# A change to a kernel

A Trainium2 kernel in raw Bass. Each change is traced through the code before it is run; then its result is given, and at the end why.

## The inputs

From the reference program:

~~~python
kernel_name = 'mk_decoder_postln_d1_seqx_r8_07e46f'
~~~

The reference program's inputs, by name, type and shape:

~~~text
x: float32 [4, 256, 256]
ctx_1024: float32 [4, 256, 128]
L0_attn_w_qkv: float32 [6144, 256]
L0_attn_w_o: float32 [256, 2048]
L0_xattn_Wq: float32 [128, 128]
L0_xattn_bq: float32 [128]
L0_xattn_Wk: float32 [128, 128]
L0_xattn_bk: float32 [128]
L0_ffn_weight: float32 [256, 256]
L0_ffn_gate_w: float32 [8, 256]
L0_ffn_A_w: float32 [8, 16, 256]
L0_ffn_B_w: float32 [8, 256, 16]
~~~

## The kernel

This version passes the check below. Parts that the changes do not touch are left out, as marked.

~~~python
from contextlib import ExitStack
import concourse.bass as bass
from concourse import mybir
F32 = mybir.dt.float32
F32R = mybir.dt.float32r
ALU = mybir.AluOpType
ACT = mybir.ActivationFunctionType
AX = mybir.AxisListType
P = 128
BATCH, SEQ, DM = 4, 256, 256
HEADS, HD, WINDOW = 16, 128, 64
CTX = 128
EXPERTS, RANK = 8, 16
LORA_ALPHA = 16.0
EPS = 1e-5
SCALE = float(HD) ** -0.5
TOK = BATCH * SEQ
KT = DM // P
TILES = TOK // P
GROUPS = HEADS // 2
SLOTS = 4
HALVES = BATCH // 2
PASS = GROUPS * 2 // SLOTS
UNITS = HALVES * PASS * SLOTS
LAST_IT = HALVES * PASS - 1
PAIR = 2 * SEQ
S0 = SEQ // 2
S1 = SEQ - WINDOW
SW = S0 + S1
FW = DM + EXPERTS + EXPERTS * RANK
PIECE = 512
QK_H0, QK_H1, WV, WO = range(4)
LOADED = 16
def build(nc, x_nat, x_T, ctx_T, w_qk, w_v, w_o, cross_wT, ffn_T, lora_bT,
          rope_cos, rope_sin, score_mask, identity, below, out):
    ctx = ExitStack()
    with ctx:
        def sb(name, shape, dt=F32):
            return ctx.enter_context(nc.sbuf_tensor(name, shape, dt))
        def bank(name):
            return ctx.enter_context(nc.psum_tensor(name, [P, 512], F32))
        def sem(name):
            return ctx.enter_context(nc.semaphore(name))
# ... lines 44 to 89 left out
        before = sb("before", [P, TILES, EXPERTS, 2, EXPERTS])
# ... lines 91 to 99 left out
        def x1_T(part):
            i, n = part
            return energy[:, i // 2 % 2, :, i % 2 * P:(i % 2 + n) * P]
        def x2_T(part):
            i, n = part
            return energy[:, 2 + i // 2 % 2, :, i % 2 * P:(i % 2 + n) * P]
        def ff(part):
            i, n = part
            return ff_sb[:, i // 2 % 2, i % 2:i % 2 + n, :]
        def lora_t(part):
            i, n = part
            return lora[:, 0, i // 2 % 2, i % 2 * P:(i % 2 + n) * P].rearrange("p (m n) -> p m n", n=P)
        def lora_tT(part):
            i, n = part
            return lora[:, 1, i // 2 % 2, i % 2 * P:(i % 2 + n) * P]
        def rows(part):
            i, n = part
            return acc[:, i:i + n, :]
        def residual_in_bank(part):
            return part[0] >= 4
        def end(part):
            return part[0] + part[1]
# ... lines 122 to 134 left out
        ctx_in = [sem(f"ctx_in{i}") for i in range(2)]
        xT_in, tab_in, ffn_in = (sem(n) for n in ("xT_in", "tab_in", "ffn_in"))
        piece_in = [sem(f"piece_in{i}") for i in range(4)]
        hi_done = [sem(f"hi_done{i}") for i in range(4)]
# ... lines 139 to 147 left out
        q_scaled, k_scaled, q_rotated, k_rotated = (
            sem(n) for n in ("q_scaled", "k_scaled", "q_rotated", "k_rotated"))
        scores_ready, masked_done, exp_done, rinv_done, probs_done = (
            sem(n) for n in ("scores_ready", "masked_done", "exp_done", "rinv_done", "probs_done"))
        t_ready, t_copied, o_ready = sem("t_ready"), sem("t_copied"), sem("o_ready")
        head_hi_done, head_done = sem("head_hi_done"), sem("head_done")
# ... lines 154 to 157 left out
        ln_rstd = [sem(f"ln_rstd{i}") for i in range(3)]
        x1_done, x1T_ready, x1T_copied = sem("x1_done"), sem("x1T_ready"), sem("x1T_copied")
        xm_ready, x2_summed, x2_done, x2T_ready, x2T_copied = (
            sem(n) for n in ("xm_ready", "x2_summed", "x2_done", "x2T_ready", "x2T_copied"))
        ff_ready, ff_copied, base_done, lmax_done, lexp_done, gate_step, lora_done = (
            sem(n) for n in ("ff_ready", "ff_copied", "base_done", "lmax_done", "lexp_done", "gate_step",
                             "lora_done"))
        lT_ready, lT_copied, f_ready, x3_summed, x3_done = (
            sem(n) for n in ("lT_ready", "lT_copied", "f_ready", "x3_summed", "x3_done"))
        out_done = sem("out_done")
        loop_half = [0]
        def back(it, slot, n):
            turns, slot = divmod(slot - n, SLOTS)
            return (it + turns if turns else it), slot
        def present(it, slot, n):
            return not isinstance(it, int) or 0 <= SLOTS * it + slot - n < UNITS
        def first(it):
            return isinstance(it, int) and it == 0
        def half_of(it):
            return it // PASS if isinstance(it, int) else loop_half[0]
        def group_of(it, slot):
            return it * 2 + (slot // 2 - GROUPS * half_of(it))
        def wait(eng, semaphore, it, slot, each, plus):
            value = it * (each * SLOTS) + (each * slot + plus)
            if not isinstance(value, int) or value > 0:
                eng.wait_ge(semaphore, value)
        def wait_piece(eng, semaphore, it, slot, each=1):
            eng.wait_ge(semaphore, it * (2 * each) + each * (slot // 2 + 1))
        def all_steps(eng, step):
            for slot in range(SLOTS):
                step(0, slot)
            loop_half[0] = 0
            with eng.Fori(1, PASS) as it:
                for slot in range(SLOTS):
                    step(it, slot)
            for slot in range(SLOTS):
                step(PASS, slot)
            loop_half[0] = 1
            with eng.Fori(PASS + 1, 2 * PASS - 1) as it:
                for slot in range(SLOTS):
                    step(it, slot)
            for slot in range(SLOTS):
                step(LAST_IT, slot)
        B0, B1 = (0, 2), (2, 2)
        T4, T5, T6, T7 = ((i, 1) for i in range(4, TILES))
        def first_of_second_half(it, slot):
            return isinstance(it, int) and it == PASS and slot == 0
        def last(it, slot, n):
            return isinstance(it, int) and it == LAST_IT and slot == n
        def staged(piece):
            if piece == WV:
                return stage[:, piece, :].rearrange("p (k n) -> p k n", k=KT)
            return stage[:, piece, :]
# ... lines 211 to 218 left out
        def _(sp):
# ... lines 220 to 228 left out
            load(QK_H0, 0, 0)
            sp.dma_start(cosT[:, :], rope_cos).then_inc(tab_in, 16)
            sp.dma_start(sinT[:, :], rope_sin).then_inc(tab_in, 16)
            load(QK_H1, 0, 0)
            load(WV, 0, 0)
            sp.dma_start(mask[:, :], score_mask).then_inc(tab_in, 16)
            sp.dma_start(ident[:, :], identity).then_inc(tab_in, 16)
            load(WO, 0, 0)
            sp.dma_start(acc[:, :, :], x_nat).then_inc(y_added, LOADED)
# ... lines 238 to 259 left out
            load(QK_H1, 2 * GROUPS - 1, GROUPS - 1)
            for part in (B0, B1, T4, T5, T6, T7):
                sp.wait_ge(x3_done, end(part))
                sp.dma_start(out[:, part[0]:end(part), :], rows(part)).then_inc(out_done, 16)
            sp.wait_ge(out_done, 16 * 6)
        @block.tensor
        def _(pe):
            def three_passes(dst, w, x, first, last):
                for n, (a, b) in enumerate(((0, 0), (0, 1), (1, 0))):
                    mm = pe.matmul(dst, w[a], x[b], start=first and n == 0, stop=last and n == 2)
                return mm
# ... lines 271 to 277 left out
            def q_project(it, slot):
                wait_piece(pe, lo_done[slot % 2], it, slot)
                wait(pe, q_scaled, it, slot, 1, 0)
                project(bank_q, 0, it, slot).then_inc(q_ready, 1)
            def k_project(it, slot):
                wait(pe, k_scaled, it, slot, 1, 0)
                project(bank_k, 1, it, slot).then_inc(k_ready, 1)
            def v_project(it, slot):
                if half_of(it) == 0:
                    wait_piece(pe, lo_done[WV], it, slot)
                if first(it):
                    wait(pe, v_copied, it, slot, 1, 0)
                else:
                    wait(pe, y_added, it, slot, 1, LOADED - 3)
                for m in range(2):
                    tok = half_of(it) * PAIR + (slot % 2) * SEQ + m * P
                    for k in range(KT):
                        rhs = [v[:, k, bass.ds(group_of(it, slot) * (2 * HD), 2 * HD)] for v in (v_hi, v_lo)]
                        mm = three_passes(bank_vy[:, m * 2 * HD:(m + 1) * 2 * HD],
                                          (x_hi[:, k, tok:tok + P], x_lo[:, k, tok:tok + P]),
                                          rhs, k == 0, k == KT - 1)
                mm.then_inc(v_ready, 1)
            def scores(it, slot):
                wait(pe, q_rotated, it, slot, 1, 1)
                wait(pe, k_rotated, it, slot, 1, 1)
                q, k = qr[:, slot % 2, :], kr[:, slot % 2, :]
                for b in range(2):
                    wait(pe, masked_done, it, slot, 2, b - 1)
                    o = b * SEQ
                    pe.matmul(bank_s[b][:, 0:S0], q[:, o:o + P], k[:, o:o + P], start=True, stop=True)
                    pe.matmul(bank_s[b][:, S0:SW], q[:, o + P:o + SEQ], k[:, o + WINDOW:o + SEQ],
                              start=True, stop=True).then_inc(scores_ready, 1)
            def transposes(it, slot):
                for b in range(2):
                    wait(pe, probs_done, it, slot, 2, b + 1)
                    wait(pe, t_copied, it, slot, 2, b - 1)
                    t, p = bank_t[b], probs[:, b, :]
                    pe.transpose(t[:, 0:P], p[:, 0:P], ident[:, :])
                    pe.transpose(t[:, P:P + WINDOW], p[0:WINDOW, P:2 * P], ident[0:WINDOW, 0:WINDOW])
                    pe.transpose(t[:, P + WINDOW:SW], p[:, 2 * P:3 * P], ident[:, :]).then_inc(t_ready, 1)
            def attend(it, slot):
                pair, j = divmod(slot, 2)
                wait(pe, head_done, it, slot, 1, 0)
                for b in range(2):
                    wait(pe, v_copied, it, 2 * pair, 1, b + 1)
                    wait(pe, t_copied, it, slot, 2, b + 1)
                    o = b * SEQ
                    v = vals[:, pair, b, :, j * HD:(j + 1) * HD]
                    pe.matmul(bank_o[:, o:o + P + WINDOW], v[:, 0, :], probs_T[:, b, 0:P + WINDOW],
                              start=True, stop=False, skip_group_check=True)
                    pe.matmul(bank_o[:, o + P:o + SEQ], v[:, 1, :], probs_T[:, b, P + WINDOW:SW],
                              start=False, stop=True, skip_group_check=True).then_inc(o_ready, 1)
            def add_residual(part, bank, stop):
                return pe.matmul(bank[:, 0:DM], ident[:, :], acc[:, part[0], :], start=False, stop=stop)
            def last_out_project(part):
                i = part[0]
                pe.wait_ge(head_done, UNITS)
                c = (i - 4) * P
                for j in range(2):
                    o = ((GROUPS - 1) * 2 + j) * DM
                    mm = three_passes(bank_y[i][:, 0:DM],
                                      (head_hi[:, 2 + j, c:c + P], head_lo[:, 2 + j, c:c + P]),
                                      [w[:, o:o + DM] for w in (o_hi, o_lo)], j == 0, False)
                pe.wait_ge(y_added, LOADED + UNITS - 5 + i // 2)
                add_residual(part, bank_y[i], True).then_inc(last_y_ready, 1)
            def out_project(it, slot):
                pair, b = divmod(slot, 2)
                if half_of(it) == 0:
                    wait_piece(pe, lo_done[WO], it, slot)
                wait(pe, head_done, it, 2 * pair, 1, 2)
                if present(it, slot, -3):
                    wait(pe, v_copied, *back(it, slot, -3), 1, 1)
                else:
                    wait(pe, y_added, it, slot, 1, LOADED)
                for m in range(2):
                    c = b * SEQ + m * P
                    for j in range(2):
                        rhs = [w[:, bass.ds(group_of(it, slot) * (2 * DM) + j * DM, DM)] for w in (o_hi, o_lo)]
                        mm = three_passes(bank_vy[:, m * DM:(m + 1) * DM],
                                          (head_hi[:, 2 * pair + j, c:c + P], head_lo[:, 2 * pair + j, c:c + P]),
                                          rhs, j == 0, j == 1)
                mm.then_inc(y_ready, 1)
            def step(it, slot):
                if last(it, slot, 2):
                    pe.wait_ge(x2_summed, end(B0))
                if first_of_second_half(it, slot):
                    pe.wait_ge(x_split, 2)
                q_project(it, slot)
                if last(it, slot, 2):
                    x2_transposes(B0)
                k_project(it, slot)
                if last(it, slot, 2):
                    pe.wait_ge(masked_done, 2 * (UNITS - 3))
                    feed_forward(B0)
                if first(it) and slot == 0:
                    cross_energy()
                if first(it) and slot == 1:
                    cross_transposes()
                if present(it, slot, 1):
                    v_project(*back(it, slot, 1))
                if last(it, slot, 1):
                    pe.wait_ge(x1T_copied, end(B0))
                if last(it, slot, 2):
                    pe.wait_ge(x2T_copied, end(B0))
                if last(it, slot, 3):
                    pe.wait_ge(x1T_copied, end(B1))
                    pe.wait_ge(lT_copied, end(B0))
                if present(it, slot, 2):
                    transposes(*back(it, slot, 2))
                if first(it) and slot == 1:
                    pe.wait_ge(mix_copied, BATCH)
                if last(it, slot, 2):
                    pe.wait_ge(ff_copied, end(B0))
                if present(it, slot, 1):
                    scores(*back(it, slot, 1))
                if last(it, slot, 1):
                    pe.wait_ge(q_scaled, UNITS - 2)
                    cross_mix(B0)
                if last(it, slot, 3):
                    pe.wait_ge(q_scaled, UNITS)
                    lora_add(B0)
                if present(it, slot, 2):
                    attend(*back(it, slot, 2))
                if present(it, slot, 4):
                    out_project(*back(it, slot, 4))
                if last(it, slot, 0):
                    x1_transposes(B0)
                if last(it, slot, 2):
                    x1_transposes(B1)
                    lora_transposes(B0)
            def cross_project():
                for n in range(4):
                    pe.wait_ge(ctx_in[n // 2], (32, 16)[n // 2])
                    w, o = (xq_w, xk_w)[n % 2], (n // 2) * PAIR
                    pe.matmul(proj_bank[n][:, :], w[:, :], ctx_sb[:, o:o + PAIR],
                              start=True, stop=True).then_inc(xproj_ready, 1)
            def cross_energy():
                pe.wait_ge(xproj_copied, 4)
                for b in range(BATCH):
                    for m in range(2):
                        o = b * SEQ
                        mm = pe.matmul(proj_bank[b][:, m * SEQ:(m + 1) * SEQ],
                                       xq_sb[:, o + m * P:o + (m + 1) * P], xk_sb[:, o:o + SEQ],
                                       start=True, stop=True)
                    mm.then_inc(energy_ready, 1)
            def cross_transposes():
                for b in range(BATCH):
                    pe.wait_ge(energy_done, b + 1)
                    for k in range(2):
                        for m in range(2):
                            c = k * SEQ + m * P
                            mm = pe.transpose(proj_bank[b][:, c:c + P], energy[:, b, m, k * P:(k + 1) * P],
                                              ident[:, :])
                    mm.then_inc(mix_ready, 1)
            def transpose_part(part, dst):
                i, n = part
                for k in range(KT):
                    for m in range(n):
                        c = (k * n + m) * P
                        mm = pe.transpose(dst[:, c:c + P], acc[:, i + m, k * P:(k + 1) * P], ident[:, :])
                return mm
            def x1_transposes(part):
                pe.wait_ge(x1_done, end(part))
                transpose_part(part, bank_x1T[part[0]]).then_inc(x1T_ready, part[1])
            def cross_mix(part):
                i, n = part
                pe.wait_ge(x1T_copied, end(part))
                for m in range(n):
                    for k in range(KT):
                        mm = pe.matmul(bank_xm[i][:, m * SEQ:(m + 1) * SEQ], x1_T(part)[:, k, m * P:(m + 1) * P],
                                       mix_T[:, i // 2, k, :], start=(k == 0),
                                       stop=(k == KT - 1 and not residual_in_bank(part)))
                if residual_in_bank(part):
                    mm = add_residual(part, bank_xm[i], True)
                mm.then_inc(xm_ready, n)
            def x2_transposes(part):
                pe.wait_ge(x2_done, end(part))
                transpose_part(part, bank_x2T[part[0]]).then_inc(x2T_ready, part[1])
            def feed_forward(part):
                i, n = part
                pe.wait_ge(x2T_copied, end(part))
                if part == B0:
                    pe.wait_ge(ffn_in, 48)
                for m in range(n):
                    for k in range(KT):
                        mm = pe.matmul(bank_ff[i][m][:, 0:FW], x2_T(part)[:, k, m * P:(m + 1) * P],
                                       ffn_w[:, k, :], start=(k == 0), stop=(k == KT - 1))
                    mm.then_inc(ff_ready, 1)
            def last_gates(part):
                pe.wait_ge(x2T_copied, end(part))
                for k in range(KT):
                    mm = pe.matmul(bank_x2T[part[0]][:, DM:FW], x2_T(part)[:, k, :], ffn_w[:, k, DM:FW],
                                   start=(k == 0), stop=(k == KT - 1))
                mm.then_inc(ff_ready, 1)
            def last_dense(part):
                for k in range(KT):
                    pe.matmul(bank_f[part[0]][:, 0:DM], x2_T(part)[:, k, :], ffn_w[:, k, 0:DM],
                              start=(k == 0), stop=False)
                add_residual(part, bank_f[part[0]], False)
            def lora_transposes(part):
                i, n = part
                pe.wait_ge(lora_done, end(part))
                for m in range(n):
                    mm = pe.transpose(bank_lT[i][:, m * P:(m + 1) * P], lora_t(part)[:, m, :], ident[:, :])
                mm.then_inc(lT_ready, n)
            def lora_add(part):
                i, n = part
                pe.wait_ge(lT_copied, end(part))
                for m in range(n):
                    mm = pe.matmul(bank_f[i][:, m * DM:(m + 1) * DM], lora_tT(part)[:, m * P:(m + 1) * P],
                                   lora_b[:, :], start=not residual_in_bank(part), stop=True)
                mm.then_inc(f_ready, n)
            cross_project()
            pe.wait_ge(x_split, 1)
            pe.wait_ge(tab_in, 64)
            all_steps(pe, step)
            scores(LAST_IT, 3)
            pe.wait_ge(x3_summed, end(B0))
            cross_mix(B1)
            transposes(LAST_IT, 2)
            v_project(LAST_IT, 3)
            attend(LAST_IT, 2)
            out_project(LAST_IT, 0)
            pe.wait_ge(k_scaled, UNITS)
            x2_transposes(B1)
            transposes(LAST_IT, 3)
            pe.wait_ge(masked_done, 2 * UNITS)
            feed_forward(B1)
            attend(LAST_IT, 3)
            out_project(LAST_IT, 1)
            last_out_project(T4)
            pe.wait_ge(ff_copied, end(B1))
            last_out_project(T5)
            lora_transposes(B1)
            last_out_project(T6)
            lora_add(B1)
            pe.wait_ge(y_added, LOADED + UNITS - 2)
            last_out_project(T7)
            x1_transposes(T4)
            x1_transposes(T5)
            cross_mix(T4)
            pe.wait_ge(x3_summed, end(B1))
            x1_transposes(T6)
            cross_mix(T5)
            x1_transposes(T7)
            cross_mix(T6)
            x2_transposes(T4)
            cross_mix(T7)
            last_gates(T4)
            last_dense(T4)
            x2_transposes(T5)
            last_gates(T5)
            last_dense(T5)
            x2_transposes(T6)
            last_gates(T6)
            lora_transposes(T4)
            lora_add(T4)
            last_dense(T6)
            x2_transposes(T7)
            last_gates(T7)
            lora_transposes(T5)
            lora_add(T5)
            last_dense(T7)
            for part in (T6, T7):
                lora_transposes(part)
                lora_add(part)
        @block.vector
        def _(dve):
            def q_scale(it, slot):
                rotate(it, slot, q_ready, q_rotated, bank_q, 0).then_inc(q_scaled, 1)
            def k_scale(it, slot):
                rotate(it, slot, k_ready, k_rotated, bank_k, 2).then_inc(k_scaled, 1)
            def rotate(it, slot, ready, rotated, src, n):
                wait(dve, ready, it, slot, 1, 1)
                wait(dve, rotated, it, slot, 1, 0)
                h = HD // 2
                dve.tensor_tensor(rope[:, n, :], src[:, :], cosT[:, :], ALU.mult)
                dve.tensor_tensor(rope[0:h, n + 1, :], src[h:HD, :], sinT[h:HD, :], ALU.mult)
                return dve.tensor_tensor(rope[h:HD, n + 1, :], src[0:h, :], sinT[0:h, :], ALU.mult)
            def mask_and_max(it, slot):
                for b in range(2):
                    wait(dve, scores_ready, it, slot, 2, b + 1)
                    wait(dve, exp_done, it, slot, 2, b - 1)
                    dve.memset(carrier[0:1, 2 * slot + b:2 * slot + b + 1], 0.0)
                    for t, (a, z) in enumerate(((0, S0), (S0, SW))):
                        last = dve.tensor_tensor_reduce(masked[:, b, a:z], bank_s[b][:, a:z], mask[:, a:z],
                                                        -SCALE, 3e38, ALU.add, ALU.min, nmin[:, b, t:t + 1])
                    last.then_inc(masked_done, 1)
            def normalise(it, slot):
                for b in range(2):
                    wait(dve, exp_done, it, slot, 2, b + 1)
                    dve.reciprocal(rinv[:, b, :], rsum[:, b, :]).then_inc(rinv_done, 1)
                    wait(dve, rinv_done, it, slot, 2, b + 1)
                    dve.tensor_scalar(probs[:, b, 0:S0], probs[:, b, 0:S0], rinv[:, b, 0:1], None, ALU.mult)
                    dve.tensor_scalar(probs[:, b, P + WINDOW:], probs[:, b, P + WINDOW:], rinv[:, b, 1:2],
                                      None, ALU.mult).then_inc(probs_done, 1)
            def head_low(it, slot):
                wait(dve, head_hi_done, it, slot, 1, 1)
                dve.tensor_tensor(head_lo[:, slot, :], bank_o[:, :], head_hi[:, slot, :].bitcast(F32),
                                  ALU.subtract).then_inc(head_done, 1)
            def add_output(it, slot):
                wait(dve, y_ready, it, slot, 1, 1)
                wait(dve, y_added, it, slot, 1, LOADED)
                sums = rows((4 * half_of(it) + 2 * (slot % 2), 2)).rearrange("p m n -> p (m n)")
                dve.tensor_tensor(sums, bank_vy[:, :], sums, ALU.add).then_inc(y_added, 1)
            def cross_max(b):
                dve.wait_ge(energy_ready, b + 1)
                dve.tensor_reduce(xmax[:, b, :], proj_bank[b][:, :].rearrange("p (m n) -> p m n", m=2),
                                  AX.X, ALU.max, negate=True).then_inc(xmax_done, 1)
            def cross_normalise(b):
                dve.wait_ge(xexp_done, b + 1)
                dve.reciprocal(xinv[:, b, :], xsum[:, b, :]).then_inc(xinv_done, 1)
                dve.wait_ge(xinv_done, b + 1)
                for m in range(2):
                    last = dve.tensor_scalar(energy[:, b, m, :], energy[:, b, m, :], xinv[:, b, m:m + 1],
                                             None, ALU.mult)
                last.then_inc(energy_done, 1)
            def split_x_first():
                dve.wait_ge(xT_in, 16)
                dve.tensor_copy(x_hi[:, :, 0:PAIR], x_first).then_inc(xhi_done, 1)
                dve.wait_ge(xhi_done, 1)
                dve.tensor_tensor(x_lo[:, :, 0:PAIR], x_first, x_hi[:, :, 0:PAIR].bitcast(F32),
                                  ALU.subtract).then_inc(x_split, 1)
            def step(it, slot):
                q_scale(it, slot)
                k_scale(it, slot)
                if last(it, slot, 0):
                    norm_sums(0, B0)
                if last(it, slot, 1):
                    norm_sums(0, B1)
                if first(it) and slot == 0:
                    for b in range(BATCH):
                        cross_max(b)
                    for b in range(BATCH):
                        cross_normalise(b)
                if last(it, slot, 2):
                    gating(B0)
                if present(it, slot, 1):
                    mask_and_max(*back(it, slot, 1))
                if last(it, slot, 0):
                    norm_apply(0, B0, x1_done)
                if present(it, slot, 1):
                    normalise(*back(it, slot, 1))
                if last(it, slot, 1):
                    ln2_sums(B0)
                if last(it, slot, 2):
                    norm_apply(0, B1, x1_done)
                if last(it, slot, 3):
                    ln3_sums(B0)
                if present(it, slot, 4):
                    add_output(*back(it, slot, 4))
                if last(it, slot, 1):
                    norm_apply(1, B0, x2_done)
                if present(it, slot, 2):
                    head_low(*back(it, slot, 2))
                if last(it, slot, 3):
                    norm_apply(2, B0, x3_done)
            counted = 0
            def summed(part, m):
                return bank_y[m][:, 0:DM] if residual_in_bank(part) else acc[:, m, :]
            def norm_sums(norm, part):
                nonlocal counted
                i, n = part
                for m in range(i, i + n):
                    dve.bn_stats(stats[:, m, :], summed(part, m)).then_inc(ln_stats, 1)
                counted += n
                dve.wait_ge(ln_stats, counted)
                for m in range(i, i + n):
                    last = dve.bn_aggr(moments[:, norm, m, :], stats[:, m, :])
                last.then_inc(ln_moments[norm], n)
            def norm_apply(norm, part, done):
                dve.wait_ge(ln_rstd[norm], end(part))
                for m in range(part[0], end(part)):
                    dve.tensor_scalar(acc[:, m, :], summed(part, m), moments[:, norm, m, 0:1],
                                      rstd[:, norm, m:m + 1], ALU.subtract, ALU.mult).then_inc(done, 1)
            def last_sums(norm, part, ready, value):
                dve.wait_ge(ready, value)
                norm_sums(norm, part)
            def ln2_sums(part):
                i, n = part
                dve.wait_ge(x1_done, end(part))
                dve.wait_ge(xm_ready, end(part))
                dve.tensor_tensor(rows(part), bank_xm[i][:, 0:n * DM].rearrange("p (m n) -> p m n", m=n),
                                  rows(part), ALU.add).then_inc(x2_summed, n)
                dve.wait_ge(x2_summed, end(part))
                norm_sums(1, part)
            gates = 0
            def counted_gate(instruction):
                nonlocal gates
                gates += 1
                instruction.then_inc(gate_step, 1)
                return gates
            def gating(part):
                (i, n), e8, z = part, EXPERTS, end(part)
                f = ff(part)
                logit = f[:, :, DM:DM + e8]
                dve.wait_ge(ff_copied, z)
                dve.tensor_reduce(nlmax[:, i:z], logit, AX.X, ALU.max, negate=True).then_inc(lmax_done, n)
                for t in range(i, z):
                    other = logit[:, t - i, :].unsqueeze(1).to_broadcast([P, e8, e8])
                    mine = logit[:, t - i, :].unsqueeze(2).to_broadcast([P, e8, e8])
                    larger, equal = before[:, t, :, 0, :], before[:, t, :, 1, :]
                    compared = counted_gate(dve.tensor_tensor(equal, other, mine, ALU.is_equal))
                    dve.tensor_tensor(larger, other, mine, ALU.is_gt)
                    dve.wait_ge(gate_step, compared)
                    made = counted_gate(dve.tensor_tensor(
                        equal, equal, tri[:, :].rearrange("p (e f) -> p e f", f=e8), ALU.mult))
                dve.wait_ge(gate_step, made)
                made = counted_gate(dve.tensor_reduce(
                    rank[:, i * e8:z * e8], before[:, i:z, :, :, :].rearrange("p m e t f -> p (m e) (t f)"),
                    AX.X, ALU.add))
                dve.wait_ge(lexp_done, z)
                dve.wait_ge(gate_step, made)
                for t in range(i, z):
                    made = counted_gate(dve.scalar_tensor_tensor(
                        chosen[:, t, :], rank[:, t * e8:(t + 1) * e8], 1.5, lexp[:, t, :], ALU.is_lt, ALU.mult,
                        accum_out=gsum[:, t:t + 1]))
                dve.wait_ge(gate_step, made)
                made = counted_gate(dve.reciprocal(ginv[:, i:z], gsum[:, i:z]))
                dve.wait_ge(gate_step, made)
                for t in range(i, z):
                    dve.scalar_tensor_tensor(lora_t(part)[:, t - i, :].rearrange("p (e r) -> p e r", e=e8),
                                             f[:, t - i, DM + e8:FW].rearrange("p (e r) -> p e r", e=e8),
                                             ginv[:, t:t + 1],
                                             chosen[:, t, :].unsqueeze(2).to_broadcast([P, e8, RANK]),
                                             ALU.mult, ALU.mult).then_inc(lora_done, 1)
            def ln3_sums(part):
                i, n = part
                dve.wait_ge(base_done, end(part))
                dve.wait_ge(f_ready, end(part))
                dve.tensor_tensor(rows(part), bank_f[i][:, 0:n * DM].rearrange("p (m n) -> p m n", m=n),
                                  rows(part), ALU.add).then_inc(x3_summed, n)
                dve.wait_ge(x3_summed, end(part))
                norm_sums(2, part)
            for b in range(2):
                dve.memset(probs[:, b, P:P + WINDOW], 0.0).then_inc(zeroed, 1)
            dve.memset(power[:, :], -0.5).then_inc(zeroed, 1)
            split_x_first()
            dve.wait_ge(x_split, 1)
            dve.wait_ge(tab_in, 64)
            all_steps(dve, step)
            mask_and_max(LAST_IT, 3)
            normalise(LAST_IT, 3)
            ln2_sums(B1)
            norm_apply(1, B1, x2_done)
            head_low(LAST_IT, 2)
            add_output(LAST_IT, 0)
            head_low(LAST_IT, 3)
            gating(B1)
            add_output(LAST_IT, 1)
            last_sums(0, T4, last_y_ready, 1)
            last_sums(0, T5, last_y_ready, 2)
            norm_apply(0, T4, x1_done)
            ln3_sums(B1)
            norm_apply(0, T5, x1_done)
            last_sums(0, T6, last_y_ready, 3)
            last_sums(0, T7, last_y_ready, 4)
            norm_apply(0, T6, x1_done)
            norm_apply(2, B1, x3_done)
            norm_apply(0, T7, x1_done)
            last_sums(1, T4, xm_ready, end(T4))
            last_sums(1, T5, xm_ready, end(T5))
            norm_apply(1, T4, x2_done)
            last_sums(1, T6, xm_ready, end(T6))
            norm_apply(1, T5, x2_done)
            last_sums(1, T7, xm_ready, end(T7))
            norm_apply(1, T6, x2_done)
            gating(T4)
            norm_apply(1, T7, x2_done)
            gating(T5)
            last_sums(2, T4, f_ready, end(T4))
            gating(T6)
            norm_apply(2, T4, x3_done)
            last_sums(2, T5, f_ready, end(T5))
            gating(T7)
            norm_apply(2, T5, x3_done)
            last_sums(2, T6, f_ready, end(T6))
            last_sums(2, T7, f_ready, end(T7))
            norm_apply(2, T6, x3_done)
            norm_apply(2, T7, x3_done)
        @block.scalar
        def _(act):
            def weight_high(piece, it, slot):
                wait_piece(act, piece_in[piece], it, slot, 16)
                if piece in (QK_H0, QK_H1):
                    wait(act, k_ready, it, slot, 1, -1)
                act.activation(weight_part(piece, it, slot, 0), staged(piece), ACT.Copy).then_inc(hi_done[piece], 1)
            def copy_probs(it, slot):
                for b in range(2):
                    wait(act, t_ready, it, slot, 2, b + 1)
                    wait(act, o_ready, it, slot, 2, b - 1)
                    act.activation(probs_T[:, b, :], bank_t[b][:, 0:SW], ACT.Copy).then_inc(t_copied, 1)
            def head_high(it, slot):
                wait(act, o_ready, it, slot, 2, 2)
                if not first(it):
                    wait(act, y_added, it, 2 * (slot // 2), 1, LOADED - 2)
                act.activation(head_hi[:, slot, :], bank_o[:, :], ACT.Copy).then_inc(head_hi_done, 1)
            def exps(it, slot):
                for b in range(2):
                    wait(act, masked_done, it, slot, 2, b + 1)
                    wait(act, t_ready, it, slot, 2, b - 1)
                    act.activation(probs[:, b, 0:S0], masked[:, b, 0:S0], ACT.Exp, bias=nmin[:, b, 0:1],
                                   scale=-1.0, accum_out=rsum[:, b, 0:1])
                    act.activation(probs[:, b, P + WINDOW:], masked[:, b, S0:SW], ACT.Exp, bias=nmin[:, b, 1:2],
                                   scale=-1.0, accum_out=rsum[:, b, 1:2]).then_inc(exp_done, 1)
            def copy_values(it, slot):
                pair, b = divmod(slot, 2)
                wait(act, v_ready, it, slot, 1, 1)
                wait(act, o_ready, it, 2 * pair, 2, -4)
                act.activation(vals[:, pair, b, :, :].rearrange("p m n -> p (m n)"), bank_vy[:, :],
                               ACT.Copy).then_inc(v_copied, 1)
            def step(it, slot):
                if present(it, slot, -1):
                    ahead = back(it, slot, -1)
                    weight_high(ahead[1] % 2, *ahead)
                if half_of(it) == 0:
                    weight_high((WV, WO)[slot % 2], it, slot)
                if last(it, slot, 2):
                    copy_x2T(B0)
                if first(it) and slot == 2:
                    act.wait_ge(xT2_in, 16)
                    act.activation(x_hi[:, :, PAIR:2 * PAIR], x_second, ACT.Copy).then_inc(xhi_done, 1)
                if first(it) and slot == 0:
                    cross_exps()
                if first(it) and slot == 1:
                    copy_mix()
                if last(it, slot, 2):
                    copy_ff(B0)
                if present(it, slot, 1):
                    copy_values(*back(it, slot, 1))
                if present(it, slot, 2):
                    copy_probs(*back(it, slot, 2))
                if last(it, slot, 2):
                    gate_exps(B0)
                if present(it, slot, 1):
                    exps(*back(it, slot, 1))
                if present(it, slot, 2):
                    head_high(*back(it, slot, 2))
                if last(it, slot, 0):
                    copy_x1T(B0)
                if last(it, slot, 2):
                    copy_x1T(B1)
                    copy_loraT(B0)
            def cross_exps():
                for b in range(BATCH):
                    act.wait_ge(xmax_done, b + 1)
                    for m in range(2):
                        last = act.activation(energy[:, b, m, :], proj_bank[b][:, m * SEQ:(m + 1) * SEQ], ACT.Exp,
                                              bias=xmax[:, b, m:m + 1], accum_out=xsum[:, b, m:m + 1])
                    last.then_inc(xexp_done, 1)
            def copy_mix():
                for b in range(BATCH):
                    act.wait_ge(mix_ready, b + 1)
                    act.activation(mix_T[:, b, :, :].rearrange("p k n -> p (k n)"), proj_bank[b][:, :],
                                   ACT.Copy).then_inc(mix_copied, 1)
            def add_bias(n):
                act.wait_ge(xproj_ready, n + 1)
                act.wait_ge(ctx_in[0], 32)
                dst, o = (xq_sb, xk_sb)[n % 2], (n // 2) * PAIR
                act.activation(dst[:, o:o + PAIR], proj_bank[n][:, :], ACT.Identity,
                               bias=xbias[:, n % 2:n % 2 + 1]).then_inc(xproj_copied, 1)
            def copy_T(src, dst, part, copied):
                n = part[1] * P
                act.activation(dst, src[:, 0:KT * n].rearrange("p (k n) -> p k n", k=KT),
                               ACT.Copy).then_inc(copied, part[1])
            def copy_x1T(part):
                act.wait_ge(x1T_ready, end(part))
                copy_T(bank_x1T[part[0]], x1_T(part), part, x1T_copied)
            def copy_x2T(part):
                act.wait_ge(x2T_ready, end(part))
                copy_T(bank_x2T[part[0]], x2_T(part), part, x2T_copied)
            def copy_ff(part):
                o = DM if residual_in_bank(part) else 0
                for m in range(part[1]):
                    act.wait_ge(ff_ready, part[0] + m + 1)
                    act.activation(ff(part)[:, m, o:FW], bank_ff[part[0]][m][:, o:FW],
                                   ACT.Copy).then_inc(ff_copied, 1)
            def gate_exps(part):
                act.wait_ge(lmax_done, end(part))
                for m in range(part[1]):
                    i = part[0] + m
                    act.activation(lexp[:, i, :], ff(part)[:, m, DM:DM + EXPERTS], ACT.Exp,
                                   bias=nlmax[:, i:i + 1]).then_inc(lexp_done, 1)
            def copy_loraT(part):
                act.wait_ge(lT_ready, end(part))
                act.activation(lora_tT(part), bank_lT[part[0]][:, 0:part[1] * P],
                               ACT.Copy, scale=LORA_ALPHA).then_inc(lT_copied, part[1])
            add_bias(0)
            weight_high(QK_H0, 0, 0)
            for n in (1, 2, 3):
                add_bias(n)
            act.wait_ge(zeroed, 3)
            all_steps(act, step)
            exps(LAST_IT, 3)
            copy_probs(LAST_IT, 2)
            copy_values(LAST_IT, 3)
            head_high(LAST_IT, 2)
            copy_x2T(B1)
            copy_probs(LAST_IT, 3)
            copy_ff(B1)
            head_high(LAST_IT, 3)
            gate_exps(B1)
            copy_loraT(B1)
            for part in (T4, T5, T6, T7):
                copy_x1T(part)
            copy_x2T(T4)
            copy_ff(T4)
            copy_x2T(T5)
            copy_ff(T5)
            gate_exps(T4)
            copy_x2T(T6)
            copy_ff(T6)
            copy_loraT(T4)
            gate_exps(T5)
            copy_x2T(T7)
            copy_ff(T7)
            copy_loraT(T5)
            gate_exps(T6)
            copy_loraT(T6)
            gate_exps(T7)
            copy_loraT(T7)
        @block.gpsimd
        def _(pool):
# ... lines 901 to 904 left out
                                   ALU.subtract).then_inc(lo_done[piece], 1)
            def rotate(it, slot, scaled, n, dst, rotated):
                wait(pool, scaled, it, slot, 1, 1)
                wait(pool, scores_ready, it, slot, 2, -2)
                pool.tensor_tensor(dst[:, slot % 2, :], rope[:, n, :], rope[:, n + 1, :],
                                   ALU.add).then_inc(rotated, 1)
            def step(it, slot):
                if present(it, slot, -1):
                    ahead = back(it, slot, -1)
                    weight_low(ahead[1] % 2, *ahead)
                if half_of(it) == 0:
                    weight_low((WV, WO)[slot % 2], it, slot)
                rotate(it, slot, q_scaled, 0, qr, q_rotated)
                rotate(it, slot, k_scaled, 2, kr, k_rotated)
                if first(it) and slot == 2:
                    pool.wait_ge(xhi_done, 2)
                    pool.tensor_tensor(x_lo[:, :, PAIR:2 * PAIR], x_second,
                                       x_hi[:, :, PAIR:2 * PAIR].bitcast(F32), ALU.subtract).then_inc(x_split, 1)
                if last(it, slot, 0):
                    inverse_std(0, B0)
                if last(it, slot, 1):
                    inverse_std(0, B1)
                if last(it, slot, 1):
                    inverse_std(1, B0)
                if last(it, slot, 2):
                    add_dense(B0)
                if last(it, slot, 3):
                    inverse_std(2, B0)
            count = 0
            def inverse_std(norm, part):
                nonlocal count
                i, z = part[0], end(part)
                pool.wait_ge(ln_moments[norm], z)
                pool.tensor_scalar(veps[:, norm, i:z], moments[:, norm, i:z, 1], EPS, None,
                                   ALU.add).then_inc(ln_veps, 1)
                count += 1
                pool.wait_ge(ln_veps, count)
                pool.tensor_tensor(rstd[:, norm, i:z], veps[:, norm, i:z], power[:, 0:z - i],
                                   ALU.pow).then_inc(ln_rstd[norm], z - i)
            def add_dense(part):
                pool.wait_ge(ff_copied, end(part))
                pool.tensor_tensor(rows(part), rows(part), ff(part)[:, :, 0:DM],
                                   ALU.add).then_inc(base_done, part[1])
            pool.wait_ge(zeroed, 3)
            weight_low(QK_H0, 0, 0)
            all_steps(pool, step)
            inverse_std(1, B1)
            add_dense(B1)
            inverse_std(0, T4)
            inverse_std(0, T5)
            inverse_std(2, B1)
            inverse_std(0, T6)
            inverse_std(0, T7)
            for part in (T4, T5, T6, T7):
                inverse_std(1, part)
            for part in (T4, T5, T6, T7):
                inverse_std(2, part)
def kernel(**inputs):
# ... lines 963 to 995 left out
    lay |= {
        "rope_cos": np.tile(np.concatenate([cos, cos]), (1, 2)),
        "rope_sin": np.tile(np.concatenate([sin, -sin]), (1, 2)),
        "score_mask": np.where(seen, f32(0), f32(-1e30)),
        "identity": np.eye(P, dtype=f32),
        "below": np.tile((expert[None, :] < expert[:, None]).astype(f32).reshape(1, -1), (P, 1)),
# ... lines 1002 to 1004 left out
    for name, value in lay.items():
        arrays[name + "_dram"] = np.ascontiguousarray(value)
        args.append(nc.dram_tensor(name + "_dram", value.shape, F32, kind="ExternalInput").ap())
    args.append(nc.dram_tensor("out_dram", (P, TILES, DM), F32, kind="ExternalOutput").ap())
# ... lines 1009 to 1013 left out
~~~

## The check

Each version is built for the chip and then run in the instruction-level simulator with its race detector on. The run must end, and the outputs must be finite and agree with the reference within bounds. A version can fail by a data race, a semaphore race, a deadlock, NaN or inf, wrong values, a read of memory that it has not written, or a refusal by the build. The simulator fills memory that was never written with NaN and refuses most reads of bytes that still belong to an earlier tile. The race detector takes semaphore waits and drains, with what follows from them, as order. Queue order serves between TensorE's matmuls and transposes, except in the row-tile case below; on another engine it does not order a compute instruction's write after an earlier compute instruction's read, whatever the distance. It also counts as data races, when nothing orders them, two engines on one PSUM bank and 32-partition quadrant, reads included; two matmuls from different row tiles of one tiling mode into one bank and quadrant; and two Pool instructions in which different Q7 cores both read or both write the same 16 partitions, the cores being counted from each operand's start partition. A wait on an engine's compute instruction covers its earlier compute instructions. Most reads of SBUF or PSUM bytes last written under another tensor's name are refused, padding included.

## Change 1, to the kernel above

~~~diff
--- before.py
+++ after.py
@@ -363,22 +363,25 @@
                 if first_of_second_half(it, slot):
                     pe.wait_ge(x_split, 2)
                 q_project(it, slot)
+                if last(it, slot, 1):
+                    x1_transposes(B0)
+                if last(it, slot, 3):
+                    x1_transposes(B1)
+                    lora_transposes(B0)
+                k_project(it, slot)
                 if last(it, slot, 2):
                     x2_transposes(B0)
-                k_project(it, slot)
-                if last(it, slot, 2):
-                    pe.wait_ge(masked_done, 2 * (UNITS - 3))
-                    feed_forward(B0)
                 if first(it) and slot == 0:
                     cross_energy()
                 if first(it) and slot == 1:
                     cross_transposes()
                 if present(it, slot, 1):
                     v_project(*back(it, slot, 1))
+                if last(it, slot, 2):
+                    pe.wait_ge(masked_done, 2 * (UNITS - 3))
+                    feed_forward(B0)
                 if last(it, slot, 1):
                     pe.wait_ge(x1T_copied, end(B0))
-                if last(it, slot, 2):
-                    pe.wait_ge(x2T_copied, end(B0))
                 if last(it, slot, 3):
                     pe.wait_ge(x1T_copied, end(B1))
                     pe.wait_ge(lT_copied, end(B0))
@@ -386,25 +389,20 @@
                     transposes(*back(it, slot, 2))
                 if first(it) and slot == 1:
                     pe.wait_ge(mix_copied, BATCH)
-                if last(it, slot, 2):
-                    pe.wait_ge(ff_copied, end(B0))
-                if present(it, slot, 1):
-                    scores(*back(it, slot, 1))
                 if last(it, slot, 1):
                     pe.wait_ge(q_scaled, UNITS - 2)
                     cross_mix(B0)
+                if last(it, slot, 2):
+                    pe.wait_ge(ff_copied, end(B0))
                 if last(it, slot, 3):
                     pe.wait_ge(q_scaled, UNITS)
                     lora_add(B0)
+                if present(it, slot, 1):
+                    scores(*back(it, slot, 1))
                 if present(it, slot, 2):
                     attend(*back(it, slot, 2))
                 if present(it, slot, 4):
                     out_project(*back(it, slot, 4))
-                if last(it, slot, 0):
-                    x1_transposes(B0)
-                if last(it, slot, 2):
-                    x1_transposes(B1)
-                    lora_transposes(B0)
             def cross_project():
                 for n in range(4):
                     pe.wait_ge(ctx_in[n // 2], (32, 16)[n // 2])
@@ -421,6 +419,7 @@
                                        start=True, stop=True)
                     mm.then_inc(energy_ready, 1)
             def cross_transposes():
+                pe.wait_ge(tab_in, 64)
                 for b in range(BATCH):
                     pe.wait_ge(energy_done, b + 1)
                     for k in range(2):
@@ -489,21 +488,20 @@
                 mm.then_inc(f_ready, n)
             cross_project()
             pe.wait_ge(x_split, 1)
-            pe.wait_ge(tab_in, 64)
             all_steps(pe, step)
+            transposes(LAST_IT, 2)
             scores(LAST_IT, 3)
             pe.wait_ge(x3_summed, end(B0))
             cross_mix(B1)
-            transposes(LAST_IT, 2)
             v_project(LAST_IT, 3)
             attend(LAST_IT, 2)
+            transposes(LAST_IT, 3)
             out_project(LAST_IT, 0)
             pe.wait_ge(k_scaled, UNITS)
             x2_transposes(B1)
-            transposes(LAST_IT, 3)
+            attend(LAST_IT, 3)
             pe.wait_ge(masked_done, 2 * UNITS)
             feed_forward(B1)
-            attend(LAST_IT, 3)
             out_project(LAST_IT, 1)
             last_out_project(T4)
             pe.wait_ge(ff_copied, end(B1))
@@ -524,20 +522,20 @@
             x2_transposes(T4)
             cross_mix(T7)
             last_gates(T4)
+            x2_transposes(T5)
             last_dense(T4)
-            x2_transposes(T5)
             last_gates(T5)
+            x2_transposes(T6)
             last_dense(T5)
-            x2_transposes(T6)
             last_gates(T6)
+            x2_transposes(T7)
             lora_transposes(T4)
+            last_dense(T6)
             lora_add(T4)
-            last_dense(T6)
-            x2_transposes(T7)
             last_gates(T7)
             lora_transposes(T5)
+            last_dense(T7)
             lora_add(T5)
-            last_dense(T7)
             for part in (T6, T7):
                 lora_transposes(part)
                 lora_add(part)
@@ -601,35 +599,34 @@
             def step(it, slot):
                 q_scale(it, slot)
                 k_scale(it, slot)
-                if last(it, slot, 0):
-                    norm_sums(0, B0)
-                if last(it, slot, 1):
-                    norm_sums(0, B1)
                 if first(it) and slot == 0:
                     for b in range(BATCH):
                         cross_max(b)
                     for b in range(BATCH):
                         cross_normalise(b)
-                if last(it, slot, 2):
-                    gating(B0)
                 if present(it, slot, 1):
                     mask_and_max(*back(it, slot, 1))
                 if last(it, slot, 0):
-                    norm_apply(0, B0, x1_done)
-                if present(it, slot, 1):
-                    normalise(*back(it, slot, 1))
+                    norm_sums(0, B0)
+                    norm_sums(0, B1)
                 if last(it, slot, 1):
                     ln2_sums(B0)
                 if last(it, slot, 2):
-                    norm_apply(0, B1, x1_done)
+                    gating(B0)
                 if last(it, slot, 3):
                     ln3_sums(B0)
+                if present(it, slot, 1):
+                    normalise(*back(it, slot, 1))
                 if present(it, slot, 4):
                     add_output(*back(it, slot, 4))
+                if present(it, slot, 2):
+                    head_low(*back(it, slot, 2))
+                if last(it, slot, 0):
+                    norm_apply(0, B0, x1_done)
                 if last(it, slot, 1):
                     norm_apply(1, B0, x2_done)
-                if present(it, slot, 2):
-                    head_low(*back(it, slot, 2))
+                if last(it, slot, 2):
+                    norm_apply(0, B1, x1_done)
                 if last(it, slot, 3):
                     norm_apply(2, B0, x3_done)
             counted = 0
@@ -719,8 +716,8 @@
             mask_and_max(LAST_IT, 3)
             normalise(LAST_IT, 3)
             ln2_sums(B1)
+            head_low(LAST_IT, 2)
             norm_apply(1, B1, x2_done)
-            head_low(LAST_IT, 2)
             add_output(LAST_IT, 0)
             head_low(LAST_IT, 3)
             gating(B1)
@@ -792,6 +789,11 @@
                     weight_high(ahead[1] % 2, *ahead)
                 if half_of(it) == 0:
                     weight_high((WV, WO)[slot % 2], it, slot)
+                if last(it, slot, 1):
+                    copy_x1T(B0)
+                if last(it, slot, 3):
+                    copy_x1T(B1)
+                    copy_loraT(B0)
                 if last(it, slot, 2):
                     copy_x2T(B0)
                 if first(it) and slot == 2:
@@ -801,23 +803,18 @@
                     cross_exps()
                 if first(it) and slot == 1:
                     copy_mix()
+                if present(it, slot, 1):
+                    copy_values(*back(it, slot, 1))
                 if last(it, slot, 2):
                     copy_ff(B0)
-                if present(it, slot, 1):
-                    copy_values(*back(it, slot, 1))
                 if present(it, slot, 2):
                     copy_probs(*back(it, slot, 2))
+                if present(it, slot, 1):
+                    exps(*back(it, slot, 1))
                 if last(it, slot, 2):
                     gate_exps(B0)
-                if present(it, slot, 1):
-                    exps(*back(it, slot, 1))
                 if present(it, slot, 2):
                     head_high(*back(it, slot, 2))
-                if last(it, slot, 0):
-                    copy_x1T(B0)
-                if last(it, slot, 2):
-                    copy_x1T(B1)
-                    copy_loraT(B0)
             def cross_exps():
                 for b in range(BATCH):
                     act.wait_ge(xmax_done, b + 1)
@@ -868,14 +865,14 @@
                 add_bias(n)
             act.wait_ge(zeroed, 3)
             all_steps(act, step)
+            copy_probs(LAST_IT, 2)
             exps(LAST_IT, 3)
-            copy_probs(LAST_IT, 2)
             copy_values(LAST_IT, 3)
             head_high(LAST_IT, 2)
+            copy_probs(LAST_IT, 3)
             copy_x2T(B1)
-            copy_probs(LAST_IT, 3)
+            head_high(LAST_IT, 3)
             copy_ff(B1)
-            head_high(LAST_IT, 3)
             gate_exps(B1)
             copy_loraT(B1)
             for part in (T4, T5, T6, T7):
@@ -922,7 +919,6 @@
                                        x_hi[:, :, PAIR:2 * PAIR].bitcast(F32), ALU.subtract).then_inc(x_split, 1)
                 if last(it, slot, 0):
                     inverse_std(0, B0)
-                if last(it, slot, 1):
                     inverse_std(0, B1)
                 if last(it, slot, 1):
                     inverse_std(1, B0)
~~~

### Trace

1. Hunks in order.
- PE `step`: `x1_transposes(B0)` moves from the end of slot 0 to slot 1 after `q_project`. `x1_transposes(B1)` and `lora_transposes(B0)` move from the end of slot 2 into slot 3. `x2_transposes(B0)` follows `k_project`; `feed_forward(B0)` follows `v_project`. The explicit x2T_copied wait goes. `cross_mix(B0)` and `lora_add(B0)` precede `scores`.
- PE: the `tab_in` wait moves into `cross_transposes`.
- PE tail: transposes(2), transposes(3) and attend(3) move earlier; the T parts reorder x2_transposes, last_dense and lora_add.
- DVE `step`: norm_sums(0,B1) moves to slot 0; the LN and gating calls move; in the DVE tail head_low(2) precedes norm_apply(1,B1).
- ACT: copies move to match; copy_probs precedes exps in the tail.
- Pool: inverse_std(0,B1) moves to slot 0.

2. Constants: PASS=4, UNITS=32, LAST_IT=7; slots 0..3 are units 28..31. The line allocating bank aliases is left out, so aliases are inferred only from waits.

3. Is `ident` read before it lands? Early slots use it first in `cross_transposes` (slot 1), which now waits `tab_in, 64`; ordinary transposes begin in slot 2. cross_project and cross_energy do not use it. Closed.

4. Slot 0, DVE: norm_sums(0,B0) and (0,B1) read rows 0..3. Their last add was unit 15, and DVE's later `wait(dve, y_added, ...)` has covered it. ln_moments[0] reaches 4; Pool waits 2, then 4. norm_apply(0,B0) waits ln_rstd 2 and ends slot 0. `stats` is rewritten by norm 1 only after moments→rstd→apply. Closed.

5. Slot 1: PE does q(29), then waits x1_done 2, produced after head_low(26) and add_output(24), both fed by PE slot 0. ACT first issues weight_high for slot 2 (k_ready 29, met by slot 0), then copy_x1T. The x1T target was free after slot 0's attend waited t_copied; only q, k and v projections used to stand between it and its copy wait, and none shares it. The wait still precedes transposes(27). cross_mix needs q_scaled 30 and x1T_copied 2, both independent of scores(28). mask_and_max(28) then sees scores, and ln2_sums sees xm_ready 2. No cycle.

6. Slot 2: q waits x2_summed 2; x2_transposes waits x2_done 2, from the end of DVE slot 1. Does the removed x2T_copied wait expose transposes(28)? `feed_forward` has `pe.wait_ge(x2T_copied, end(part))` and comes before it. Its other wait is masked_done 58, i.e. unit 28, masked in slot 1. ACT runs copy_x2T, copy_values(29), copy_ff, matching PE's x2T, v, ff. scores(29) follows ff_copied 2, so the banks fed to ff stay protected.

7. Can exps and gating lock? ACT exps(29) waits masked_done 59/60 and t_ready 57/58. DVE masks before gating, PE transposes(28) before scores(29). Then gate_exps finds lmax_done 2 from gating's first instruction, and gating gets lexp_done. normalise(29) follows. Closed. norm_apply(0,B1) needs ln_rstd[0] 4, long met.

8. Slot 3: x1_done 4 comes after head_low(28), fed by attend(28) in PE slot 2. lora_done 2 comes from gating. ACT has no weight_high for unit 32, so it copies x1T(B1) and loraT(B0). PE's waits 4 and 2 precede transposes(29). lora_add waits q_scaled 32, made before mask(30). ln3_sums gets f_ready 2 and Pool's base_done 2.

9. Tail: transposes(30) waits probs_done 61/62 from slot 3. ACT copy_probs(30) waits o_ready 59/60... correction: 2·30−1=59 for b=0 and 60 for b=1, both from attend(29). exps(31) waits t_ready 61/62, met. attend(30) needs head_done 30 and v_copied 32. transposes(31) waits probs_done 63/64 and t_copied 61/62; normalise(31) depends on neither later call. head_low(30) now precedes x2_done 4, but head_high(30) needs only attend(30), issued first. attend(31) needs head_done 31 and t_copied 64, copied before copy_x2T(B1). head_high(31) precedes copy_ff(B1), as attend(31) precedes feed_forward(B1). out_project(1) waits y_added 45, from add_output(28). No cycle.

10. T parts: `summed` uses bank_y[m] for all three norms, so xm and f of a T part lie in bank_y. last_dense(T6) and (T7) follow x2_done 7 and 8, so norm_apply has finished reading. x2T(T7) waits for norm_apply(1,T7), after gating(T4), which needs gate_exps(T4) but not copy_loraT(T4). Could x2T(T7) share a bank with lT(T4), or f(T7) with lT(T5)? The passing order would allow that reuse and the new one would not. bank_f is in bank_y; the lT and x2T aliases are left out, so this remains a limited risk. Delayed lora_adds still wait lT_copied and follow their own dense starts; no intervening start is shown in that bank.

11. Waits balance and no cycle appears. The riskiest visible access is transposes(28) after x2T(B0), closed by the wait inside `feed_forward`. The remaining doubt is the T-part aliasing. The forecast is a pass.

Verdict before the run: it passes the check (chance of passing: 83 in 100).

### Result

The version passed the check.

## Why change 1 passed

A near version deadlocked:

~~~text
DeadlockException: Deadlock detected!
simulate(): machine quiescent with 8 timeline(s) still parked — deadlock:
  Core 0: ACT waits for PE, PE waits for ACT.
  The program has branches, so an instruction said to be still to come may never run.
  Core 0: ACT is stuck at I-3823 (EventSemaphore, just before kernel.py:771): o_ready (Sem145) is 61 and must be >= 62. PE I-1855 (Matmult, kernel.py:328) would add 1, but comes 2 instructions after I-1853, where PE is stuck; 2 more instructions would add to it.
[cut]
~~~

From that version to this one:

~~~diff
--- before.py
+++ after.py
@@ -494,6 +494,6 @@
             pe.wait_ge(x3_summed, end(B0))
             cross_mix(B1)
+            v_project(LAST_IT, 3)
             attend(LAST_IT, 2)
-            v_project(LAST_IT, 3)
             transposes(LAST_IT, 3)
             out_project(LAST_IT, 0)
@@ -868,6 +868,6 @@
             copy_probs(LAST_IT, 2)
             exps(LAST_IT, 3)
+            copy_values(LAST_IT, 3)
             head_high(LAST_IT, 2)
-            copy_values(LAST_IT, 3)
             copy_probs(LAST_IT, 3)
             copy_x2T(B1)
~~~

The delicate place is the tail of units 30 and 31. `attend(LAST_IT, 2)` has pair 1, so `wait(pe, v_copied, it, 2 * pair, 1, b + 1)` asks for 31 and then 32. Count 32 is unit 31's value copy. It needs `v_project(LAST_IT, 3)` on PE, then `copy_values(LAST_IT, 3)` on ACT. The changed tail keeps `v_project` before `attend`, and `copy_values` before `head_high`, whose wait is o_ready 62.

The near version reverses both pairs. PE passes b=0, which makes o_ready 61, then parks at b=1 on v_copied 32, whose projection stands behind it. ACT parks in `head_high` on o_ready 62. The message shows exactly this: o_ready "is 61 and must be >= 62", with the incrementing PE matmul two instructions after the one where PE is stuck. That PE waits on v_copied is read from the code; the message printed does not name that semaphore. By the code, either swap alone would also close a cycle (not run). The deciding rule comes from the code: a wait on an in-order queue cannot be met by work queued behind it.

The trace in hindsight. The forecast was right. Step 9 decided the tail: it gives "attend(30) needs head_done 30 and v_copied 32", which recounts correctly. It never names the producers, `v_project(LAST_IT, 3)` and `copy_values(LAST_IT, 3)`, nor their places before `attend` and `head_high`, so its "No cycle" leaves the most fragile order unproved. Two steps undercount waits, without harm to the forecast. Step 6 gives `feed_forward(B0)` one other wait, but it also waits on ffn_in 48, which the change leaves as it was. Step 9 says head_high(30) "needs only attend(30)", but it also waits on y_added 44, which add_output(27) makes in DVE's slot 3, ahead of the tail. Steps 5, 6 and 10 rested partly on bank aliases whose lines are left out. The pass settles for the checker the doubts of step 10, x2T(T7) against lT(T4) and f(T7) against lT(T5); it settles nothing about the chip.

To carry over. When projections, attention and copies are reordered in the tail of a hand-synchronised pipeline, compute each wait's number for the last units, find the call that makes that count, and check on every queue of the chain that it stands ahead of the wait.
